# A change to a kernel

A Trainium2 kernel in Tile. Each change is traced through the code before it is run; then its result is given, and at the end why.

## The inputs

From the reference program:

~~~python
kernel_name = 'mk_seq_preln_d1_jaxref_r4_8f8f4c'
~~~

The reference program's inputs, by name, type and shape:

~~~text
L0_attn_x: float32 [8, 512, 256]
L0_attn_Wqkv_w: float32 [768, 256]
L0_attn_Wqkv_b: float32 [768]
L0_attn_conv_w: float32 [256, 256, 3]
L0_attn_conv_b: float32 [256]
L0_attn_out_w: float32 [256, 256]
L0_attn_out_b: float32 [256]
L0_ffn_wq: float32 [256, 256]
L0_ffn_wk: float32 [256, 256]
L0_ffn_wv: float32 [256, 256]
L0_ffn_wo: float32 [256, 256]
L0_ffn_w_router: float32 [256, 8]
L0_ffn_wg: float32 [8, 256, 704]
L0_ffn_wu: float32 [8, 256, 704]
L0_ffn_wd: float32 [8, 704, 256]
L0_ffn_g1: float32 [256]
L0_ffn_g2: float32 [256]
~~~

## The kernel

This version passes the check below.

~~~python
import math
from contextlib import ExitStack
import concourse.bass as bass
import concourse.tile as tile
from concourse import mybir
from concourse.masks import make_causal_mask, make_identity
from concourse._compat import with_exitstack
F32 = mybir.dt.float32
AF = mybir.ActivationFunctionType
ALU = mybir.AluOpType
AX = mybir.AxisListType
PSUM = bass.MemoryType.PSUM
P = 128
B, S, D = 8, 512, 256
H, HD = 16, 16
HP = 32
G = 4
NC = S // P
NT = B * NC
DC = D // P
NE, HID = 8, 704
HT = HID // P
TAIL = HID - HT * P
NK = HT + 1
LN_EPS = 1e-5
RMS_EPS = 1e-6
SCALE = 1.0 / math.sqrt(HD)
MASKED = -1e30
@with_exitstack
def block_kernel(
    ctx: ExitStack,
    tc: tile.TileContext,
    x: bass.AP,
    wqkvT: bass.AP,
    bqkv: bass.AP,
    convT: bass.AP,
    conv_b: bass.AP,
    outT: bass.AP,
    out_b: bass.AP,
    wq: bass.AP,
    wk: bass.AP,
    wv: bass.AP,
    wo: bass.AP,
    w_router: bass.AP,
    wg: bass.AP,
    wu: bass.AP,
    wd: bass.AP,
    g1: bass.AP,
    g2: bass.AP,
    cos: bass.AP,
    sin: bass.AP,
    out: bass.AP,
):
    nc = tc.nc
    const = ctx.enter_context(tc.tile_pool(name="const", bufs=1))
    keep = ctx.enter_context(tc.tile_pool(name="keep", bufs=1))
    acc = keep.tile([P, NT, D], F32, tag="acc", name="acc")
    xmT = keep.tile([P, DC, B * S], F32, tag="xmT", name="xmT")
    logits = keep.tile([P, NT, NE], F32, tag="logits", name="logits")
    nc.sync.dma_start(acc[:, 0:NC, :], x[0:S, :].rearrange("(c p) d -> p c d", p=P))
    ident = const.tile([P, P], F32, tag="ident", name="ident")
    make_identity(nc, ident)
    neghalf = const.tile([P, NC], F32, tag="neghalf", name="neghalf")
    nc.gpsimd.memset(neghalf, -0.5)
    wr_sb = const.tile([P, DC, NE], F32, tag="wr", name="wr_sb")
    g1_sb = const.tile([P, DC], F32, tag="g1", name="g1_sb")
    g2_sb = const.tile([P, DC], F32, tag="g2", name="g2_sb")
    with ExitStack() as att:
        wp = att.enter_context(tc.tile_pool(name="wp", bufs=1))
        def weight(src, n, name):
            t = wp.tile([P, DC, n], F32, tag=name, name=name)
            nc.sync.dma_start(t, src.rearrange("(c p) n -> p c n", p=P))
            return t
        def row(src, n, name):
            t = wp.tile([P, n], F32, tag=name, name=name)
            nc.gpsimd.dma_start(t, src.partition_broadcast(P))
            return t
        wqkv_sb = weight(wqkvT, 3 * D, "wqkv_sb")
        bqkv_sb = row(bqkv, 3 * D, "bqkv_sb")
        conv_sb = wp.tile([P, DC, 3, D], F32, tag="conv", name="conv_sb")
        nc.sync.dma_start(conv_sb, convT.rearrange("(c p) k o -> p c k o", p=P))
        convb_sb = row(conv_b, D, "convb_sb")
        outw_sb = weight(outT, D, "outw_sb")
        outb_sb = row(out_b, D, "outb_sb")
        wqkv2_sb = wp.tile([P, DC, 3 * D], F32, tag="wqkv2", name="wqkv2_sb")
        for i, w in enumerate((wq, wk, wv)):
            nc.sync.dma_start(
                wqkv2_sb[:, :, i * D : (i + 1) * D], w.rearrange("(c p) n -> p c n", p=P)
            )
        wo_sb = weight(wo, D, "wo_sb")
        cos_sb = wp.tile([P, NC, HD // 2], F32, tag="cos", name="cos_sb")
        sin_sb = wp.tile([P, NC, HD // 2], F32, tag="sin", name="sin_sb")
        nsin_sb = wp.tile([P, NC, HD // 2], F32, tag="nsin", name="nsin_sb")
        nc.sync.dma_start(cos_sb, cos.rearrange("(c p) f -> p c f", p=P))
        nc.sync.dma_start(sin_sb, sin.rearrange("(c p) f -> p c f", p=P))
        nc.vector.tensor_scalar_mul(nsin_sb, sin_sb, -1.0)
        nc.sync.dma_start(wr_sb, w_router.rearrange("(c p) e -> p c e", p=P))
        nc.sync.dma_start(g1_sb, g1)
        nc.sync.dma_start(g2_sb, g2)
        for b in range(1, B):
            nc.sync.dma_start(
                acc[:, b * NC : (b + 1) * NC, :],
                x[b * S : (b + 1) * S, :].rearrange("(c p) d -> p c d", p=P),
            )
        mask = wp.tile([P, P], F32, tag="mask", name="mask")
        make_causal_mask(nc, mask, MASKED)
        nat = [wp.tile([P, 2, H, HP], F32, tag=f"nat{i}", name=f"nat{i}") for i in range(2)]
        mp = [wp.tile([P, NC, G, HP], F32, tag=f"mp{i}", name=f"mp{i}") for i in range(2)]
        va = [wp.tile([P, NC, H, HP], F32, tag=f"va{i}", name=f"va{i}") for i in range(2)]
        for t in nat:
            nc.vector.memset(t, 0.0)
            nc.vector.memset(t[:, 1, :, HD : HD + 1], 1.0)
        for t in mp:
            nc.vector.memset(t, 0.0)
        for t in va:
            nc.vector.memset(t, 0.0)
            nc.vector.memset(t[:, :, :, HD : HD + 1], 1.0)
        turn = {"nat": 0, "mp": 0, "va": 0}
        def take(name, bufs):
            turn[name] += 1
            return bufs[turn[name] % len(bufs)]
        big = att.enter_context(tc.tile_pool(name="big", bufs=2))
        small = att.enter_context(tc.tile_pool(name="small", bufs=4))
        ps_sc = att.enter_context(tc.tile_pool(name="ps_sc", bufs=2, space=PSUM))
        ps_av = att.enter_context(tc.tile_pool(name="ps_av", bufs=2, space=PSUM))
        ps_mm = att.enter_context(tc.tile_pool(name="ps_mm", bufs=2, space=PSUM))
        def mm_tile():
            return ps_mm.tile([P, 512], F32, tag="mm", name="mm")
        def tokens_tile(name):
            return big.tile([P, DC, S + 2], F32, tag="dT", name=name, bufs=3)
        def layernorm_stats(src):
            mv = small.tile([P, NC, 2], F32, tag="mv", name="mv")
            for c in range(NC):
                st = small.tile([P, 6], F32, tag="st", name="st")
                nc.vector.bn_stats(st, src[:, c, :])
                nc.vector.bn_aggr(mv[:, c, :], st)
            rstd = small.tile([P, NC], F32, tag="rstd", name="rstd")
            nc.gpsimd.tensor_scalar_add(rstd, mv[:, :, 1], LN_EPS)
            nc.gpsimd.tensor_tensor(rstd, rstd, neghalf, ALU.pow)
            return mv, rstd
        def transpose_to(dst, src, scale=None):
            ps = mm_tile()
            for c in range(DC):
                nc.tensor.transpose(ps[:, c * P : (c + 1) * P], src[:, c * P : (c + 1) * P], ident)
            if scale is None:
                nc.scalar.copy(dst, ps[:, : DC * P].rearrange("p (c t) -> p c t", c=DC))
            else:
                for c in range(DC):
                    nc.scalar.mul(dst[:, c, :], ps[:, c * P : (c + 1) * P], scale[:, c : c + 1])
        def project(ps, srcT, c, w, n0, n1):
            for d in range(DC):
                nc.tensor.matmul(
                    ps,
                    srcT[:, d, c * P : (c + 1) * P],
                    w[:, d, n0:n1],
                    start=(d == 0),
                    stop=(d == DC - 1),
                )
        def heads_to(dst, src, c):
            ps = mm_tile()
            for g in range(G):
                nc.tensor.transpose(
                    ps[:, g * P : (g + 1) * P],
                    src[:, g * G : (g + 1) * G, :].rearrange("p h e -> p (h e)"),
                    ident,
                )
            nc.scalar.copy(
                dst[:, :, c * P : (c + 1) * P], ps.rearrange("p (g t) -> p g t", g=G)
            )
        def attention(qT, kT, v, put):
            cTs = []
            for g in range(G):
                m = take("mp", mp)
                for p2 in range(2):
                    for c in range(NC):
                        n = (c + 1) * P
                        sc = ps_sc.tile([P, 2, 512], F32, tag="sc", name="sc")
                        for i in range(2):
                            r = (2 * p2 + i) * HP
                            nc.tensor.matmul(
                                sc[:, i, :n],
                                qT[r : r + HD, g, c * P : n],
                                kT[r : r + HD, g, :n],
                                start=True,
                                stop=True,
                            )
                        nc.vector.tensor_tensor(
                            sc[:, :, c * P : n],
                            sc[:, :, c * P : n],
                            mask.unsqueeze(1).to_broadcast([P, 2, P]),
                            ALU.add,
                        )
                        nc.vector.tensor_reduce(
                            m[:, c, 2 * p2 : 2 * p2 + 2, HD], sc[:, :, :n], AX.X, ALU.max, negate=True
                        )
                mT = mm_tile()
                for c in range(NC):
                    nc.tensor.transpose(
                        mT[:, c * P : (c + 1) * P], m[:, c, :, :].rearrange("p h e -> p (h e)"), ident
                    )
                nc.vector.tensor_add(qT[:, g, :], qT[:, g, :], mT)
                av = ps_av.tile([P, S], F32, tag="av", name="av")
                for p2 in range(2):
                    for c in range(NC):
                        n = S - c * P
                        sc = ps_sc.tile([P, 2, 512], F32, tag="sc", name="scT")
                        for i in range(2):
                            r = (2 * p2 + i) * HP
                            nc.tensor.matmul(
                                sc[:, i, :n],
                                kT[r : r + HD + 1, g, c * P : (c + 1) * P],
                                qT[r : r + HD + 1, g, c * P : S],
                                start=True,
                                stop=True,
                            )
                        pr = big.tile([P, 2, S], F32, tag="pr", name="pr", bufs=3)
                        nc.scalar.activation(pr[:, :, :n], sc[:, :, :n], AF.Exp, scale=SCALE)
                        nc.gpsimd.affine_select(
                            out=pr[:, :, :P],
                            in_=pr[:, :, :P],
                            pattern=[[0, 2], [1, P]],
                            compare_op=ALU.is_ge,
                            fill=0.0,
                            base=0,
                            channel_multiplier=-1,
                        )
                        for i in range(2):
                            j = 2 * p2 + i
                            nc.tensor.matmul(
                                av[j * HP : (j + 1) * HP, c * P : S],
                                v[:, c, g * G + j, :],
                                pr[:, i, :n],
                                start=(c == 0),
                                stop=(c == NC - 1),
                            )
                cT = big.tile([P, S], F32, tag="cT", name="cT", bufs=5)
                nc.scalar.copy(cT, av)
                cTs.append(cT)
            for c in range(NC):
                ps = mm_tile()
                for g in range(G):
                    nc.tensor.transpose(
                        ps[:, g * P : (g + 1) * P], cTs[g][:, c * P : (c + 1) * P], ident
                    )
                ps = ps.rearrange("p (h e) -> p h e", e=HP)
                rec = small.tile([P, H, 1], F32, tag="rec", name="rec")
                nc.vector.reciprocal(rec, ps[:, :, HD : HD + 1])
                cn = small.tile([P, D], F32, tag="cn", name="cn")
                nc.vector.tensor_tensor(
                    cn.rearrange("p (h e) -> p h e", e=HD),
                    ps[:, :, :HD],
                    rec.to_broadcast([P, H, HD]),
                    ALU.mult,
                )
                put(c, cn)
        for b in range(B):
            xb = acc[:, b * NC : (b + 1) * NC, :]
            mv, rstd = layernorm_stats(xb)
            xT = tokens_tile("xT")
            qT = big.tile([P, G, S], F32, tag="qT", name="qT")
            kT = big.tile([P, G, S], F32, tag="kT", name="kT")
            v = take("va", va)
            for c in range(NC):
                xn = small.tile([P, D], F32, tag="xn", name="xn")
                nc.vector.tensor_scalar(
                    xn, xb[:, c, :], mv[:, c, 0:1], rstd[:, c : c + 1], ALU.subtract, ALU.mult
                )
                transpose_to(xT[:, :, c * P : (c + 1) * P], xn)
                qk = mm_tile()
                project(qk, xT, c, wqkv_sb, 0, 2 * D)
                nt = take("nat", nat)
                nc.vector.tensor_tensor(
                    nt.rearrange("p a h e -> p (a h) e")[:, :, :HD],
                    qk.rearrange("p (h e) -> p h e", e=HD),
                    bqkv_sb[:, : 2 * D].rearrange("p (h e) -> p h e", e=HD),
                    ALU.add,
                )
                vp = mm_tile()
                project(vp[:, :D], xT, c, wqkv_sb, 2 * D, 3 * D)
                nc.vector.tensor_tensor(
                    v[:, c, :, :HD],
                    vp[:, :D].rearrange("p (h e) -> p h e", e=HD),
                    bqkv_sb[:, 2 * D :].rearrange("p (h e) -> p h e", e=HD),
                    ALU.add,
                )
                heads_to(qT, nt[:, 0], c)
                heads_to(kT, nt[:, 1], c)
            nc.gpsimd.tensor_tensor(xb, xb, outb_sb.unsqueeze(1).to_broadcast([P, NC, D]), ALU.add)
            cx = tokens_tile("cx")
            nc.gpsimd.memset(cx[:, :, 0:1], 0.0)
            nc.gpsimd.memset(cx[:, :, S + 1 : S + 2], 0.0)
            attention(
                qT, kT, v,
                lambda c, cn: transpose_to(cx[:, :, 1 + c * P : 1 + (c + 1) * P], cn),
            )
            q2T = big.tile([P, G, S], F32, tag="qT", name="q2T")
            for c in range(NC):
                ps = mm_tile()
                n = 0
                for k in range(3):
                    for d in range(DC):
                        nc.tensor.matmul(
                            ps[:, :D],
                            cx[:, d, c * P + k : c * P + k + P],
                            conv_sb[:, d, k, :],
                            start=(n == 0),
                            stop=(n == 3 * DC - 1),
                        )
                        n += 1
                nt = take("nat", nat)
                nc.vector.tensor_tensor(
                    nt[:, 0, :, :HD],
                    ps[:, :D].rearrange("p (h e) -> p h e", e=HD),
                    convb_sb.rearrange("p (h e) -> p h e", e=HD),
                    ALU.add,
                )
                heads_to(q2T, nt[:, 0], c)
            c2 = tokens_tile("c2")
            def put_x1(c, cn):
                transpose_to(c2[:, :, c * P : (c + 1) * P], cn)
                ps = mm_tile()
                project(ps[:, :D], c2, c, outw_sb, 0, D)
                nc.vector.tensor_add(xb[:, c, :], xb[:, c, :], ps[:, :D])
            attention(q2T, kT, v, put_x1)
            mv, rstd = layernorm_stats(xb)
            rr = small.tile([P, NC], F32, tag="rr", name="rr")
            nc.gpsimd.tensor_tensor(rr, rstd, rstd, ALU.mult)
            nc.gpsimd.tensor_tensor(rr, rr, mv[:, :, 1], ALU.mult)
            nc.gpsimd.tensor_scalar_add(rr, rr, RMS_EPS)
            nc.gpsimd.tensor_tensor(rr, rr, neghalf, ALU.pow)
            z = big.tile([P, NC, D], F32, tag="z", name="z", bufs=1)
            xT = tokens_tile("xaT")
            qT = big.tile([P, G, S], F32, tag="qT", name="qT")
            kT = big.tile([P, G, S], F32, tag="kT", name="kT")
            v = take("va", va)
            for c in range(NC):
                nc.vector.tensor_scalar(
                    z[:, c, :], xb[:, c, :], mv[:, c, 0:1], rstd[:, c : c + 1], ALU.subtract, ALU.mult
                )
                xa = small.tile([P, D], F32, tag="xn", name="xa")
                nc.vector.tensor_scalar(xa, z[:, c, :], rr[:, c : c + 1], None, ALU.mult)
                transpose_to(xT[:, :, c * P : (c + 1) * P], xa, g1_sb)
                qk = mm_tile()
                project(qk, xT, c, wqkv2_sb, 0, 2 * D)
                qk = qk.rearrange("p (h a f) -> p h a f", a=2, f=HD // 2)
                t1 = small.tile([P, 2 * H, 2, HD // 2], F32, tag="t1", name="t1", bufs=1)
                t2 = small.tile([P, 2 * H, 2, HD // 2], F32, tag="t2", name="t2", bufs=1)
                def over_heads(t):
                    return t[:, c, :].unsqueeze(1).to_broadcast([P, 2 * H, HD // 2])
                for a, s in ((0, nsin_sb), (1, sin_sb)):
                    nc.vector.tensor_tensor(t1[:, :, a, :], qk[:, :, a, :], over_heads(cos_sb), ALU.mult)
                    nc.vector.tensor_tensor(t2[:, :, a, :], qk[:, :, 1 - a, :], over_heads(s), ALU.mult)
                nt = take("nat", nat)
                nc.gpsimd.tensor_tensor(
                    nt.rearrange("p a h e -> p (a h) e")[:, :, :HD],
                    t1.rearrange("p h a f -> p h (a f)"),
                    t2.rearrange("p h a f -> p h (a f)"),
                    ALU.add,
                )
                vp = mm_tile()
                project(vp[:, :D], xT, c, wqkv2_sb, 2 * D, 3 * D)
                nc.vector.tensor_copy(
                    v[:, c, :, :HD], vp[:, :D].rearrange("p (h e) -> p h e", e=HD)
                )
                heads_to(qT, nt[:, 0], c)
                heads_to(kT, nt[:, 1], c)
            c3 = tokens_tile("c3")
            def put_h(c, cn):
                transpose_to(c3[:, :, c * P : (c + 1) * P], cn)
                ps = mm_tile()
                project(ps[:, :D], c3, c, wo_sb, 0, D)
                h = small.tile([P, D], F32, tag="h", name="h", bufs=2)
                nc.vector.tensor_add(h, z[:, c, :], ps[:, :D])
                nc.gpsimd.tensor_tensor(xb[:, c, :], xb[:, c, :], h, ALU.add)
                xm = small.tile([P, D], F32, tag="xn", name="xm")
                ss = small.tile([P, 1], F32, tag="ss", name="ss")
                nc.scalar.activation(xm, h, AF.Square, accum_out=ss)
                nc.gpsimd.tensor_scalar(ss, ss, 1.0 / D, RMS_EPS, ALU.mult, ALU.add)
                nc.gpsimd.tensor_tensor(ss, ss, neghalf[:, 0:1], ALU.pow)
                nc.vector.tensor_scalar(xm, h, ss, None, ALU.mult)
                t0 = b * S + c * P
                transpose_to(xmT[:, :, t0 : t0 + P], xm, g2_sb)
                pl = mm_tile()
                for d in range(DC):
                    nc.tensor.matmul(
                        pl[:, :NE],
                        xmT[:, d, t0 : t0 + P],
                        wr_sb[:, d, :],
                        start=(d == 0),
                        stop=(d == DC - 1),
                    )
                nc.vector.tensor_copy(logits[:, b * NC + c, :], pl[:, :NE])
            attention(qT, kT, v, put_h)
    wpool = ctx.enter_context(tc.tile_pool(name="wpool", bufs=2))
    hpool = ctx.enter_context(tc.tile_pool(name="hpool", bufs=2))
    rpool = ctx.enter_context(tc.tile_pool(name="rpool", bufs=1))
    ps_g = ctx.enter_context(tc.tile_pool(name="ps_g", bufs=2, space=PSUM))
    ps_u = ctx.enter_context(tc.tile_pool(name="ps_u", bufs=2, space=PSUM))
    ps_o = ctx.enter_context(tc.tile_pool(name="ps_o", bufs=3, space=PSUM))
    UP = HID + TAIL
    def load_expert(e):
        gu = wpool.tile([P, DC, 2 * HID], F32, tag="gu", name="gu")
        nc.sync.dma_start(gu[:, :, :HID], wg[e].rearrange("(c p) h -> p c h", p=P))
        src = wu[e].rearrange("(c p) h -> p c h", p=P)
        nc.sync.dma_start(gu[:, :, UP:], src[:, :, : HT * P])
        nc.sync.dma_start(gu[:, :, HID:UP], src[:, :, HT * P :])
        dn = wpool.tile([P, NK, D], F32, tag="dn", name="dn")
        nc.sync.dma_start(dn[:, :HT, :], wd[e, : HT * P, :].rearrange("(k p) d -> p k d", p=P))
        nc.sync.dma_start(dn[TAIL:P, HT, :], wd[e, HT * P :, :])
        return gu, dn
    def rt(shape, name):
        return rpool.tile(shape, F32, tag=name, name=name)
    full = [P, NT, NE]
    one = [P, NT, 1]
    order = rt([P, NE], "order")
    for e in range(NE):
        nc.gpsimd.memset(order[:, e : e + 1], float(NE - e))
    order_b = order.unsqueeze(1).to_broadcast(full)
    prob, red, pick1, pick2 = rt(full, "prob"), rt(one, "red"), rt(full, "pick1"), rt(full, "pick2")
    nc.vector.tensor_reduce(red, logits, AX.X, ALU.max)
    nc.vector.tensor_tensor(prob, logits, red.to_broadcast(full), ALU.subtract)
    nc.scalar.activation(prob, prob, AF.Exp)
    nc.vector.tensor_reduce(red, prob, AX.X, ALU.add)
    nc.vector.reciprocal(red, red)
    nc.vector.tensor_tensor(prob, prob, red.to_broadcast(full), ALU.mult)
    def pick_largest(pick, values):
        nc.vector.tensor_reduce(red, values, AX.X, ALU.max)
        nc.vector.tensor_tensor(pick, values, red.to_broadcast(full), ALU.is_equal)
        nc.vector.tensor_tensor(pick, pick, order_b, ALU.mult)
        nc.vector.tensor_reduce(red, pick, AX.X, ALU.max)
        nc.vector.tensor_tensor(pick, pick, red.to_broadcast(full), ALU.is_equal)
    pick_largest(pick1, prob)
    rest = rt(full, "rest")
    nc.vector.scalar_tensor_tensor(rest, pick1, -2.0, prob, ALU.mult, ALU.add)
    pick_largest(pick2, rest)
    comb = rt(full, "comb")
    nc.vector.tensor_add(pick1, pick1, pick2)
    nc.vector.tensor_mul(comb, prob, pick1)
    nc.vector.tensor_reduce(red, comb, AX.X, ALU.add)
    nc.vector.reciprocal(red, red)
    nc.vector.tensor_tensor(comb, comb, red.to_broadcast(full), ALU.mult)
    for e in range(NE):
        gu, dn = load_expert(e)
        for b in range(B):
            cols = slice(b * S, (b + 1) * S)
            def up(ps, n0):
                for d in range(DC):
                    nc.tensor.matmul(
                        ps,
                        gu[:, d, n0 : n0 + P],
                        xmT[:, d, cols],
                        start=(d == 0),
                        stop=(d == DC - 1),
                    )
            hT = hpool.tile([P, NK, S], F32, tag="hT", name="hT")
            for k in range(NK):
                pg = ps_g.tile([P, S], F32, tag="pg", name="pg")
                up(pg, k * P)
                sg = hpool.tile([P, S], F32, tag="sg", name="sg", bufs=3)
                if k < HT:
                    pu = ps_u.tile([P, S], F32, tag="pu", name="pu")
                    up(pu, UP + k * P)
                    nc.scalar.activation(sg, pg, AF.Silu)
                    nc.vector.tensor_mul(hT[:, k, :], sg, pu)
                else:
                    nc.scalar.activation(sg[TAIL:P, :], pg[:TAIL, :], AF.Silu)
                    nc.vector.tensor_mul(hT[TAIL:P, k, :], sg[TAIL:P, :], pg[TAIL:P, :])
            for c in range(NC):
                po = ps_o.tile([P, D], F32, tag="po", name="po")
                for k in range(NK):
                    r0 = 0 if k < HT else TAIL
                    nc.tensor.matmul(
                        po,
                        hT[r0:P, k, c * P : (c + 1) * P],
                        dn[r0:P, k, :],
                        start=(k == 0),
                        stop=(k == NK - 1),
                    )
                t = b * NC + c
                nc.vector.scalar_tensor_tensor(
                    acc[:, t, :], po, comb[:, t, e : e + 1], acc[:, t, :], ALU.mult, ALU.add
                )
                if e == NE - 1:
                    nc.sync.dma_start(out[t * P : (t + 1) * P, :], acc[:, t, :])
def kernel(**inputs):
    import numpy as _np
    import concourse.bacc as _bacc
    import concourse.tile as _tile
    from concourse.bass_utils import run_bass_kernel_spmd as _run
    a = {k: _np.asarray(v) for k, v in inputs.items()}
    inv = 1.0 / 10000.0 ** (_np.arange(0, HD, 2, dtype=_np.float32) / HD)
    angle = _np.einsum("i,j->ij", _np.arange(S, dtype=_np.float32), inv).astype(_np.float32)
    given = {
        "x": a["L0_attn_x"].reshape(B * S, D),
        "wqkvT": a["L0_attn_Wqkv_w"].T,
        "bqkv": a["L0_attn_Wqkv_b"],
        "convT": a["L0_attn_conv_w"].transpose(1, 2, 0),
        "conv_b": a["L0_attn_conv_b"],
        "outT": a["L0_attn_out_w"].T,
        "out_b": a["L0_attn_out_b"],
        "wq": a["L0_ffn_wq"],
        "wk": a["L0_ffn_wk"],
        "wv": a["L0_ffn_wv"],
        "wo": a["L0_ffn_wo"],
        "w_router": a["L0_ffn_w_router"],
        "wg": a["L0_ffn_wg"],
        "wu": a["L0_ffn_wu"],
        "wd": a["L0_ffn_wd"],
        "g1": a["L0_ffn_g1"].reshape(DC, P).T,
        "g2": a["L0_ffn_g2"].reshape(DC, P).T,
        "cos": _np.cos(angle),
        "sin": _np.sin(angle),
    }
    nc = _bacc.Bacc("TRN2", target_bir_lowering=False, num_devices=1)
    arrays, args = {}, []
    for name, v in given.items():
        v = _np.ascontiguousarray(v)
        arrays[f"in_{name}_dram"] = v
        args.append(
            nc.dram_tensor(f"in_{name}_dram", v.shape, mybir.dt.from_np(v.dtype), kind="ExternalInput").ap()
        )
    args.append(nc.dram_tensor("out_0_dram", (B * S, D), F32, kind="ExternalOutput").ap())
    with _tile.TileContext(nc) as tc:
        block_kernel(tc, *args)
    r = _run(nc, [arrays], core_ids=[0])
    return r.results[0]["out_0_dram"].reshape(B, S, D)
~~~

## The check

Each version is built for the chip and then run in the instruction-level simulator with its race detector on. The run must end, and the outputs must be finite and agree with the reference within bounds. A version can fail by a data race, a semaphore race, a deadlock, NaN or inf, wrong values, a read of memory that it has not written, or a refusal by the build. The simulator fills memory that was never written with NaN and refuses most reads of bytes that still belong to an earlier tile. Tile gives a tile its slot at its first write; tiles of one tag take their slots in the order in which the code first writes them, while other ready work may be reordered; a deadlock over slots is found when the kernel is built. The race detector takes semaphore waits and drains, with what follows from them, as order. Queue order serves between TensorE's matmuls and transposes, except in the row-tile case below; on another engine it does not order a compute instruction's write after an earlier compute instruction's read, whatever the distance. It also counts as data races, when nothing orders them, two engines on one PSUM bank and 32-partition quadrant, reads included; two matmuls from different row tiles of one tiling mode into one bank and quadrant; and two Pool instructions in which different Q7 cores both read or both write the same 16 partitions, the cores being counted from each operand's start partition. A wait on an engine's compute instruction covers its earlier compute instructions. Most reads of SBUF or PSUM bytes last written under another tensor's name are refused, padding included.

## Change 1, to the kernel above

~~~diff
--- before.py
+++ after.py
@@ -26,6 +26,8 @@
 RMS_EPS = 1e-6
 SCALE = 1.0 / math.sqrt(HD)
 MASKED = -1e30
+LEAD = 40
+PR_BUFS = 3
 @with_exitstack
 def block_kernel(
     ctx: ExitStack,
@@ -115,7 +117,7 @@
         for t in va:
             nc.vector.memset(t, 0.0)
             nc.vector.memset(t[:, :, :, HD : HD + 1], 1.0)
-        turn = {"nat": 0, "mp": 0, "va": 0}
+        turn = {"nat": 0, "mp": 0}
         def take(name, bufs):
             turn[name] += 1
             return bufs[turn[name] % len(bufs)]
@@ -168,7 +170,7 @@
                 dst[:, :, c * P : (c + 1) * P], ps.rearrange("p (g t) -> p g t", g=G)
             )
         def attention(qT, kT, v, put):
-            cTs = []
+            cn = big.tile([P, NC, D], F32, tag="cn", name="cn")
             for g in range(G):
                 m = take("mp", mp)
                 for p2 in range(2):
@@ -193,13 +195,26 @@
                         nc.vector.tensor_reduce(
                             m[:, c, 2 * p2 : 2 * p2 + 2, HD], sc[:, :, :n], AX.X, ALU.max, negate=True
                         )
+                        yield
                 mT = mm_tile()
                 for c in range(NC):
                     nc.tensor.transpose(
                         mT[:, c * P : (c + 1) * P], m[:, c, :, :].rearrange("p h e -> p (h e)"), ident
                     )
                 nc.vector.tensor_add(qT[:, g, :], qT[:, g, :], mT)
+                yield
                 av = ps_av.tile([P, S], F32, tag="av", name="av")
+                def times_v(p2, c, pr):
+                    for i in range(2):
+                        j = 2 * p2 + i
+                        nc.tensor.matmul(
+                            av[j * HP : (j + 1) * HP, c * P : S],
+                            v[:, c, g * G + j, :],
+                            pr[:, i, : S - c * P],
+                            start=(c == 0),
+                            stop=(c == NC - 1),
+                        )
+                behind = None
                 for p2 in range(2):
                     for c in range(NC):
                         n = S - c * P
@@ -213,7 +228,7 @@
                                 start=True,
                                 stop=True,
                             )
-                        pr = big.tile([P, 2, S], F32, tag="pr", name="pr", bufs=3)
+                        pr = big.tile([P, 2, S], F32, tag="pr", name="pr", bufs=PR_BUFS)
                         nc.scalar.activation(pr[:, :, :n], sc[:, :, :n], AF.Exp, scale=SCALE)
                         nc.gpsimd.affine_select(
                             out=pr[:, :, :P],
@@ -224,42 +239,38 @@
                             base=0,
                             channel_multiplier=-1,
                         )
-                        for i in range(2):
-                            j = 2 * p2 + i
-                            nc.tensor.matmul(
-                                av[j * HP : (j + 1) * HP, c * P : S],
-                                v[:, c, g * G + j, :],
-                                pr[:, i, :n],
-                                start=(c == 0),
-                                stop=(c == NC - 1),
-                            )
-                cT = big.tile([P, S], F32, tag="cT", name="cT", bufs=5)
+                        if behind is not None:
+                            times_v(*behind)
+                        behind = p2, c, pr
+                        yield
+                times_v(*behind)
+                cT = big.tile([P, S], F32, tag="cT", name="cT")
                 nc.scalar.copy(cT, av)
-                cTs.append(cT)
+                yield
+                ps = mm_tile()
+                for c in range(NC):
+                    nc.tensor.transpose(
+                        ps[:, c * P : (c + 1) * P], cT[:, c * P : (c + 1) * P], ident
+                    )
+                ps = ps.rearrange("p (a e) -> p a e", e=HP)
+                rec = small.tile([P, NC * G, 1], F32, tag="rec", name="rec")
+                nc.vector.reciprocal(rec, ps[:, :, HD : HD + 1])
+                ps = ps.rearrange("p (c h) e -> p c h e", h=G)
+                rec = rec.rearrange("p (c h) e -> p c h e", h=G)
+                to = cn.rearrange("p c (g h e) -> p c g h e", g=G, e=HD)[:, :, g]
+                nc.vector.tensor_tensor(
+                    to, ps[:, :, :, :HD], rec.to_broadcast([P, NC, G, HD]), ALU.mult
+                )
             for c in range(NC):
-                ps = mm_tile()
-                for g in range(G):
-                    nc.tensor.transpose(
-                        ps[:, g * P : (g + 1) * P], cTs[g][:, c * P : (c + 1) * P], ident
-                    )
-                ps = ps.rearrange("p (h e) -> p h e", e=HP)
-                rec = small.tile([P, H, 1], F32, tag="rec", name="rec")
-                nc.vector.reciprocal(rec, ps[:, :, HD : HD + 1])
-                cn = small.tile([P, D], F32, tag="cn", name="cn")
-                nc.vector.tensor_tensor(
-                    cn.rearrange("p (h e) -> p h e", e=HD),
-                    ps[:, :, :HD],
-                    rec.to_broadcast([P, H, HD]),
-                    ALU.mult,
-                )
-                put(c, cn)
-        for b in range(B):
+                put(c, cn[:, c, :])
+                yield
+        def batch(b):
             xb = acc[:, b * NC : (b + 1) * NC, :]
             mv, rstd = layernorm_stats(xb)
             xT = tokens_tile("xT")
             qT = big.tile([P, G, S], F32, tag="qT", name="qT")
             kT = big.tile([P, G, S], F32, tag="kT", name="kT")
-            v = take("va", va)
+            v = va[b % 2]
             for c in range(NC):
                 xn = small.tile([P, D], F32, tag="xn", name="xn")
                 nc.vector.tensor_scalar(
@@ -285,11 +296,12 @@
                 )
                 heads_to(qT, nt[:, 0], c)
                 heads_to(kT, nt[:, 1], c)
+                yield
             nc.gpsimd.tensor_tensor(xb, xb, outb_sb.unsqueeze(1).to_broadcast([P, NC, D]), ALU.add)
             cx = tokens_tile("cx")
             nc.gpsimd.memset(cx[:, :, 0:1], 0.0)
             nc.gpsimd.memset(cx[:, :, S + 1 : S + 2], 0.0)
-            attention(
+            yield from attention(
                 qT, kT, v,
                 lambda c, cn: transpose_to(cx[:, :, 1 + c * P : 1 + (c + 1) * P], cn),
             )
@@ -315,24 +327,25 @@
                     ALU.add,
                 )
                 heads_to(q2T, nt[:, 0], c)
+                yield
             c2 = tokens_tile("c2")
             def put_x1(c, cn):
                 transpose_to(c2[:, :, c * P : (c + 1) * P], cn)
                 ps = mm_tile()
                 project(ps[:, :D], c2, c, outw_sb, 0, D)
                 nc.vector.tensor_add(xb[:, c, :], xb[:, c, :], ps[:, :D])
-            attention(q2T, kT, v, put_x1)
+            yield from attention(q2T, kT, v, put_x1)
             mv, rstd = layernorm_stats(xb)
             rr = small.tile([P, NC], F32, tag="rr", name="rr")
             nc.gpsimd.tensor_tensor(rr, rstd, rstd, ALU.mult)
             nc.gpsimd.tensor_tensor(rr, rr, mv[:, :, 1], ALU.mult)
             nc.gpsimd.tensor_scalar_add(rr, rr, RMS_EPS)
             nc.gpsimd.tensor_tensor(rr, rr, neghalf, ALU.pow)
-            z = big.tile([P, NC, D], F32, tag="z", name="z", bufs=1)
+            z = big.tile([P, NC, D], F32, tag="z", name="z")
             xT = tokens_tile("xaT")
             qT = big.tile([P, G, S], F32, tag="qT", name="qT")
             kT = big.tile([P, G, S], F32, tag="kT", name="kT")
-            v = take("va", va)
+            v = va[b % 2]
             for c in range(NC):
                 nc.vector.tensor_scalar(
                     z[:, c, :], xb[:, c, :], mv[:, c, 0:1], rstd[:, c : c + 1], ALU.subtract, ALU.mult
@@ -364,6 +377,7 @@
                 )
                 heads_to(qT, nt[:, 0], c)
                 heads_to(kT, nt[:, 1], c)
+                yield
             c3 = tokens_tile("c3")
             def put_h(c, cn):
                 transpose_to(c3[:, :, c * P : (c + 1) * P], cn)
@@ -390,7 +404,17 @@
                         stop=(d == DC - 1),
                     )
                 nc.vector.tensor_copy(logits[:, b * NC + c, :], pl[:, :NE])
-            attention(qT, kT, v, put_h)
+            yield from attention(qT, kT, v, put_h)
+        def in_a_row(first):
+            for b in range(first, B, 2):
+                yield from batch(b)
+        running = [in_a_row(0), in_a_row(1)]
+        for _ in range(LEAD):
+            next(running[0])
+        while running:
+            for r in list(running):
+                if next(r, running) is running:
+                    running.remove(r)
     wpool = ctx.enter_context(tc.tile_pool(name="wpool", bufs=2))
     hpool = ctx.enter_context(tc.tile_pool(name="hpool", bufs=2))
     rpool = ctx.enter_context(tc.tile_pool(name="rpool", bufs=1))
~~~

### Trace

1. The diff in order.
 - New constants `LEAD = 40`, `PR_BUFS = 3`.
 - `turn` loses "va"; v becomes `va[b % 2]`, twice.
 - `cTs` goes. `cn` becomes one `big` tile [P, NC, D] per attention, tag "cn", default bufs=2; the `small` "cn" goes.
 - `yield`s are added, and the av matmuls move into `times_v`, one step behind.
 - `pr` keeps 3 buffers; `cT` goes from bufs=5 to the default 2.
 - Normalisation is per head group g, with one mm bank and `rec` [P, 16, 1].
 - The batch loop becomes the generator `batch(b)`; `z` goes from bufs=1 to 2.
 - The driver runs even and odd batches alternately, with the even stream 40 steps ahead.

2. Trip counts. Projection has 4 yields. An attention has 4·(8+1+8+1)+4 = 76. A batch has 4+76+4+76+4+76 = 240. The even stream (E) starts 40 steps before the odd stream (O), so O begins when E is in its first attention, in the third head group.

3. Do qT and kT need a third slot? In E, qT is written at steps 0-4 and last used in attention 1 (ending at 80); q2T follows at 80, the third at 160. O does the same 40 later, so writes alternate E, O, E, O with one live per stream. kT lives 0-160, then 160-240, per stream. Two slots serve.

4. dT has 3 slots. xT is live 0-4. cx is first written by its memsets after that, and read by the convolution until 84. c2 is first written in `put_x1` at about 156; xaT 160-164; c3 about 236-240. One is live per stream, so at most two in all. z lives 160-240 per stream and has 2 slots. Neither tag closes a cycle.

5. Could pr deadlock? At a yield each stream retains one pr as `behind`. When E writes its next, live tiles are E's two and O's one: three. `times_v(*behind)` then releases E's older one before O writes. The last, (p2=1, c=3), is retained over one yield and released by the `times_v(*behind)` after the loop. Three slots are enough.

6. Is `mp`, taken by a shared counter, overwritten while in use? Each m is filled over 8 steps, then transposed. E takes at 4, 22, 40, 58, 84, …; O at 44, 62, 80, 98, …. The sequence E40 (index 1), O44 (0), E58 (1), O62 (0), O80 (1), E84 (0) never repeats an index inside an 8-step window: one stream's takes lie at least 18 apart, so at most two are live, and they are consecutive takes. `va[b % 2]` gives E buffer 0 and O buffer 1; the rewrite for attention 3 comes after attention 2's last `times_v` in the same stream. `nat` is taken and consumed between yields.

7. Do `times_v` values survive deferral? It closes over av, v and g, and is called before g advances. `start=(c == 0)` covers columns 0-511 of quadrant j, and c=1..3 add onto suffixes. By the Trainium skill's PSUM page, `first_mm` clears one bank over the written quadrants only, so the four j groups in the bank stay independent. Order c = 0, 1, 2, 3 is kept.

8. Per-group normalisation: the transpose of cT chunk c puts tokens on partitions and (h, e) in columns c·128 to c·128+127. Viewed as (c h) e with e=32, column 16 is the denominator. `to` selects [P, NC, G, HD] of cn at offset g·64. Shapes are [P,4,4,16] on both sides, four dimensions, with one tensor input from PSUM. All four groups fill every byte of cn before `put`. Legal for VectorE.

9. PSUM banks: ps_sc 2·2, ps_av 2, ps_mm 2, total 8, as before.

10. SBUF space, bytes per partition while `att` is open. cT falls by 3·2048 = 6144; cn rises by 2·4096 − 4·1024 = 4096; z rises by 4096. Net +2048. The total is large, so it is added up.
 - keep: acc 32768, xmT 32768, logits 1024: 66560.
 - const, unpadded: 512+16+64+8+8 = 608.
 - wp: wqkv 6144, bqkv 3072, conv 6144, convb 1024, outw 2048, outb 1024, wqkv2 6144, wo 2048, cos/sin/nsin 384, mask 512, nat 8192, mp 4096, va 16384: 57216.
 - big: dT 3·4112 = 12336, qT 16384, kT 16384, pr 12288, cT 4096, cn 8192, z 8192: 77872.
 - small: xn 4096, t1 2048, t2 2048, h 2048, and mv, st, rstd, rec, rr, ss at 4·(32+24+16+64+16+4) = 624: 10864.
 Sum: 66560+608+57216+77872+10864 = 213120.

11. What is the limit? The Trainium skill's SBUF page gives 224 KiB active per partition less 16 KiB of DMA-descriptor scratch: 229376 − 16384 = 212992. The sum passes it by 128 bytes before any padding. With each tile rounded to 32 bytes, dT adds 48, the small statistics 272 and const 64, giving 213504, over by 512.

12. Does the count agree with the passing kernel? That version is 2048 smaller: 211072 unpadded, 211456 rounded, under 212992 by 1536. So it fits, and the growth of 2048 exceeds what it left. All pools counted are open together: keep and const span the kernel, wp, big and small lie in `att`. The expert pools open after `att` closes and do not matter. The page says "≈208 KiB", so a few hundred bytes of extra allowance in the allocator would change this result.

13. Weighing. Slot orders, mp alternation and av accumulation all close; the tightest of them is pr, closed by the release in `times_v(*behind)`. The space total passes the stated 208 KiB both with and without padding, on every schedule and before anything runs. The forecast is a build refusal for lack of SBUF space, with the approximate limit as the remaining doubt.

Verdict before the run: the build refuses it (chance of passing: 27 in 100).

### Result

The version was refused by the build.

~~~text
ValueError: Not enough space for pool "small" with 10.875 kb per partition, max_allocated=0 in MemoryType.SB. There was 10.21875 kb per partition left
  Pool allocated at kernel.py:125
  line 548, in kernel: block_kernel(tc, *args)
~~~

## Trying a fix

Steps 10 to 12 found it. The message's 10.875 kb for "small" is 10864 plus the 272 of rounding, 11136 bytes; 10.21875 kb, 10464 bytes, is left. The repair must free 672 bytes; a single `h`, which never spans a yield, frees 1024 and keeps both streams.

~~~diff
--- before.py
+++ after.py
@@ -384,5 +384,5 @@
                 ps = mm_tile()
                 project(ps[:, :D], c3, c, wo_sb, 0, D)
-                h = small.tile([P, D], F32, tag="h", name="h", bufs=2)
+                h = small.tile([P, D], F32, tag="h", name="h", bufs=1)
                 nc.vector.tensor_add(h, z[:, c, :], ps[:, :D])
                 nc.gpsimd.tensor_tensor(xb[:, c, :], xb[:, c, :], h, ALU.add)
~~~

The pool "small" falls from 11136 to 10112 bytes against 10464 left, a margin of 352; no SBUF pool opens after it inside `att`. Each `h` is written and last read inside one `put_h` call, so one slot closes no cycle. The slot orders of pr, cn, z and dT were never reached by the first build, and the reshaped normalisation was never run; these are the remaining doubt, though the counts close. Chance of passing: 83 in 100.

The patched version passed the check.

The run confirms that the freed space is enough and that the program then passes; the patched version was not run on a chip. The patch cures the fault for the check, since it removes a real excess. It gives up the second `h` buffer, so one `put_h` call's `h` waits for the previous one's last read; both streams stay. Another place is tag "xn", where one buffer fewer also frees 1024 bytes; that was not run.

## Why change 1 failed

The deciding rule, that a pool must fit in what the pools opened before it leave, is in the message; the roughly 208 KiB budget behind the forecast is from the Trainium skill's SBUF page. Before the change five `cT` buffers, a single `z` and four small `cn` tiles took 10240 + 4096 + 4096 = 18432 bytes; after it `cT`, `z` and `cn` take 4096 + 8192 + 8192 = 20480, which is 2048 more.

On a chip. The build refuses this version, so no program exists and nothing reaches a chip.

The trace in hindsight. The forecast was right, and steps 10 to 12 decided it.

Step 11 is false on the margin: "giving 213504, over by 512". The total is right, but the other printed SBUF pools come to 66560 + 672 + 57216 + 77920 = 202368, and the message's 10464 bytes left put the end at 212832, so the excess is 672. Step 12's "under 212992 by 1536" is likewise 1376 against that end. The printed lines do not show where the 160 bytes went.

The result settles step 12's doubt about an extra allowance: the space was smaller than assumed, not larger. The refusal left steps 3 to 8 untested; the patched version keeps those lines, apart from the single `h`, and its pass agrees with their conclusions.

To carry over. When a change moves or doubles buffers in a nearly full SBUF, add every open pool in padded bytes, buffers included, and allow a few hundred bytes for what the printed lines do not show, because a net 2 KiB was enough here.
